# A change to a kernel

A Trainium2 kernel in Tile. Each change is traced through the code before it is run; then its result is given, and at the end why.

## The inputs

From the reference program:

~~~python
kernel_name = 'mk_gnn_preln_d2_gnn_r8_2dc41a'
~~~

The reference program's inputs, by name, type and shape:

~~~text
x: float32 [12500, 128]
src: int32 [400000]
dst: int32 [400000]
edge_attr_42: float32 [400000, 42]
edge_weight: float32 [400000]
node_vec: float32 [12500]
L0_gnn_w_rel1: float32 [10, 128, 128]
L0_gnn_root1: float32 [128, 128]
L0_gnn_b1: float32 [128]
L0_gnn_w_rel2: float32 [10, 128, 128]
L0_gnn_root2: float32 [128, 128]
L0_gnn_b2: float32 [128]
L1_gnn_W_l: float32 [128, 128]
L1_gnn_W_r: float32 [128, 128]
L1_gnn_att: float32 [4, 32]
L1_gnn_bias: float32 [128]
~~~

## The kernel

This version passes the check below. Parts that the changes do not touch are left out, as marked.

~~~python
from contextlib import ExitStack
import concourse.bass as bass
import concourse.tile as tile
from concourse import mybir
from concourse.bass import ds
from concourse.masks import make_identity
from concourse._compat import with_exitstack
F32 = mybir.dt.float32
I32 = mybir.dt.int32
BF16 = mybir.dt.bfloat16
AF = mybir.ActivationFunctionType
OP = mybir.AluOpType
AX = mybir.AxisListType
DRAM = bass.MemoryType.DRAM
PSUM = bass.MemoryType.PSUM
P = 128
J = 25
U = 5
LOW = -1.0e30
# ... lines 20 to 39 left out
):
    nc = tc.nc
    N, D = x.shape
# ... lines 43 to 46 left out
    H, C = att.shape
    assert D == P and H * C == P and N >= P
    G = E // (P * J)
# ... lines 50 to 52 left out
    NP = N + P
    LB = 512
    LM = -(-(G * NW + U) // LB) * LB
    JC = 4
    CHUNKS = [(j, min(JC, J - j)) for j in range(0, J, JC)]
    JH = (J + 1) // 2
    HALVES = [(0, JH), (JH, J - JH)]
    RO = D + 2 * H
    consts = ctx.enter_context(tc.tile_pool(name="consts", bufs=1))
    dram = ctx.enter_context(tc.tile_pool(name="dram", bufs=1, space=DRAM))
# ... lines 63 to 65 left out
    ident = consts.tile([P, P], F32, name="ident")
# ... lines 67 to 70 left out
    pcol = consts.tile([P, 1], F32, name="pcol")
    nc.gpsimd.iota(pcol, pattern=[[0, 1]], base=0, channel_multiplier=1,
                   allow_small_or_imprecise_dtypes=True)
# ... lines 74 to 88 left out
    def normed(pool, xt):
        st = pool.tile([P, nc.vector.BN_STATS_DIM], F32, name="st")
# ... lines 91 to 93 left out
        sd = pool.tile([P, 1], F32, name="sd")
# ... lines 95 to 108 left out
    def transform(load, w_rel, root, b, table, acc, residual):
        with tc.tile_pool(name="tw", bufs=1) as wp, tc.tile_pool(name="tx", bufs=3) as xp, \
                tc.tile_pool(name="tp", bufs=2, space=PSUM) as psum:
# ... lines 112 to 118 left out
            for r in starts:
                hT = load(xp, psum, r)
                ts = xp.tile([P, (R + 1) * D], F32, name="ts")
# ... lines 122 to 147 left out
    edges = ctx.enter_context(tc.tile_pool(name="edges", bufs=1))
    src_i = edges.tile([P, G, J], I32, name="src_i")
    dst_f = edges.tile([P, G, J], F32, name="dst_f")
# ... lines 151 to 156 left out
    def analyse():
        with tc.tile_pool(name="an", bufs=1) as ap, tc.tile_pool(name="anp", bufs=1, space=PSUM) as pp:
# ... lines 159 to 197 left out
            br = ap.tile([1, G + 1], F32, name="br")
# ... lines 199 to 212 left out
            for k, (j0, n) in enumerate(HALVES):
                ch = ap.tile([P, G], F32, name=f"ch{k}")
                nc.vector.tensor_reduce(ch, wide[:, :, j0:j0 + n - 1], AX.X, OP.add)
                nc.vector.tensor_reduce(bad[:, 6 + k:7 + k], ch, AX.X, OP.max)
            nc.vector.tensor_scalar(bad[:, 6:8], bad[:, 6:8], 1.5, None, op0=OP.is_gt)
            worst = ap.tile([P, 1], F32, name="worst")
            nc.vector.tensor_reduce(worst, bad, AX.X, OP.max)
# ... lines 220 to 223 left out
            nc.tensor.matmul(pb[:, 0, :], ones[0:1, :], br[:, :G], start=True, stop=True)
# ... lines 225 to 227 left out
    def first_table():
        with tc.tile_pool(name="vw", bufs=1) as wp, tc.tile_pool(name="vx", bufs=3) as xp, \
                tc.tile_pool(name="vp", bufs=2, space=PSUM) as psum:
# ... lines 231 to 235 left out
            nc.sync.dma_start(b1c, b1.rearrange("(d o) -> d o", o=1))
            nc.sync.dma_start(accT_d[:, NP - P:], zero[:, :P])
            tv = t1_d.rearrange("(n r) d -> n (r d)", r=R)
            for r in starts:
                hT = load_x(xp, psum, r)
                ts = xp.tile([P, R * D], F32, name="ts")
                for k, c in enumerate(range(0, R * D, 512)):
                    n = min(512, R * D - c)
                    ps = psum.tile([P, 512], F32, name="ps")
                    nc.tensor.matmul(ps[:, :n], hT, wall[:, c:c + n], start=True, stop=True)
                    if k % 2:
                        nc.scalar.copy(ts[:, c:c + n], ps[:, :n])
                    else:
                        nc.vector.tensor_copy(ts[:, c:c + n], ps[:, :n])
                pa = psum.tile([P, P], F32, name="pa")
                nc.tensor.matmul(pa, wall[:, R * D:], hT, start=True, stop=True)
                at = xp.tile([P, P], F32, name="at")
                nc.scalar.activation(at, pa, AF.Identity, bias=b1c)
                nc.scalar.dma_start(tv[r:r + P, :], ts)
# ... lines 255 to 260 stand in the diff
            t2_d = sd.tile([NP * R, D], F32, name="t2_d")
# ... lines 262 to 270 stand in the diff
            iotab = sk.tile([P, P], BF16, name="iotab")
            nc.vector.tensor_copy(iotab, iota)
            ecol = sk.tile([P, G], F32, name="ecol")
            nc.vector.tensor_scalar(ecol, eb, pcol, None, op0=OP.is_equal)
            prr = sk.tile([P, G], F32, name="prr")
            nc.vector.tensor_sub(prr, prl, bb)
            nxr = sk.tile([P, G], F32, name="nxr")
# ... lines 278 to 289 stand in the diff
                    th = sq.tile([P, G], F32, name="th")
                    nc.vector.tensor_tensor(th, dst_f[:, :, 0], other, op=OP.is_equal)
                    nc.vector.tensor_mul(th, th, one)
                    pt = sqp.tile([P, P], F32, name="pt")
                    nc.tensor.transpose(pt[:G, :], th, ident)
                    pa = sq.tile([P, P], F32, name="pa")
                    nc.vector.tensor_copy(pa[:G, :], pt[:G, :])
                    nc.scalar.dma_start(pas_d[:, k, :], pa[:G, :])
                    pr = sq.tile([P, P], F32, name="pr")
                    nc.vector.tensor_scalar(pr[:G, :], pt[:G, :], -LOW, LOW, op0=OP.mult, op1=OP.add)
                    nc.scalar.dma_start(pen_d[:, k, :], pr[:G, :])
            def rows_tile(pool, name):
                t = pool.tile([P, D + 1], F32, name=name)
                return t[:, :D], t.bitcast(I32)[0:1, D:]
            def base(cell, g):
                nc.sync.dma_start(cell, dst[g * P * J:g * P * J + 1].rearrange("(o e) -> o e", o=1))
                return nc.sync.value_load(cell, min_val=0, max_val=N - P if g < G - 1 else N)
            def gather(pool, table, ids, n):
                xs = pool.tile([P, J, n], F32, name="xs")
                for j in range(J):
                    nc.gpsimd.indirect_dma_start(
# ... lines 311 to 324 stand in the diff
                def gather_halves(pool, table, ids):
                    xs = []
                    for j0, n in HALVES:
                        x = pool.tile([P, JH, D], F32, name="xs")
                        for j in range(n):
                            nc.gpsimd.indirect_dma_start(
                                out=x[:, j, :], out_offset=None, in_=table,
                                in_offset=bass.IndirectOffsetOnAxis(ap=ids[:, j0 + j:j0 + j + 1], axis=0))
                        xs.append(x)
                    return xs
                def by_slot(pool, g, k):
                    j0, n = HALVES[k]
                    wk = pool.tile([P, 2, JH], F32, name="wk")
                    for c, op in enumerate((OP.is_equal, OP.not_equal)):
                        nc.vector.scalar_tensor_tensor(wk[:, c, :n], dst_f[:, g, j0:j0 + n], dst_f[:, g, j0:j0 + 1],
                                                       w[:, g, j0:j0 + n], op0=op, op1=OP.mult)
                    return wk
                def half_sums(yp, rp, wk, xs, k):
                    n = HALVES[k][1]
                    y = yp.tile([P, 2, JH, D], F32, name="y")
                    nc.vector.tensor_mul(y[:, :, :n, :], xs[:, None, :n, :].to_broadcast([P, 2, n, D]),
                                         wk[:, :, :n, None].to_broadcast([P, 2, n, D]))
                    r = rp.tile([P, 2, D], F32, name="r")
                    nc.vector.tensor_reduce(r, y[:, :, :n, :].rearrange("p c j d -> p c d j"), AX.X, OP.add)
                    return r
                def products(yp, wk, xs, k):
                    n = HALVES[k][1]
                    y = yp.tile([P, 2, D, JH], F32, name="y")
                    for j in range(n):
                        for c in range(2):
                            nc.scalar.activation(y[:, c, :, j], xs[:, j, :], AF.Copy, scale=wk[:, c, j:j + 1])
                    return y
                def product_sums(rp, y, k):
                    n = HALVES[k][1]
                    r = rp.tile([P, 2, D], F32, name="r")
                    nc.vector.tensor_reduce(r, y[:, :, :, :n], AX.X, OP.add)
                    return r
                def one_hots(sp, g):
                    s = sp.tile([P, 4, P], F32, name="s")
# ... lines 364 to 368 left out
                def sums(ps, s, rs, rows):
                    for k in range(2):
                        for c in range(2):
                            a, b = s[:, 2 * k + c, :], rs[k][:, c, :]
                            if not rows:
                                a, b = b, a
                            nc.tensor.matmul(ps, a, b, start=(k == 0 and c == 0), stop=(k == 1 and c == 1),
                                             skip_group_check=True)
                def layer1():
                    with tc.tile_pool(name="fk", bufs=1) as kp, tc.tile_pool(name="fx", bufs=6) as xp, \
                            tc.tile_pool(name="fm", bufs=2) as mp, tc.tile_pool(name="fw", bufs=2) as wp, \
                            tc.tile_pool(name="fs", bufs=2) as sp, tc.tile_pool(name="fy", bufs=2) as yp, \
                            tc.tile_pool(name="fc", bufs=5) as cp, tc.tile_pool(name="fr", bufs=6) as rp, \
                            tc.tile_pool(name="fp", bufs=1, space=PSUM) as p1, \
                            tc.tile_pool(name="fp2", bufs=2, space=PSUM) as p2, \
                            tc.tile_pool(name="fp3", bufs=2, space=PSUM) as p3:
# ... lines 385 to 406 left out
                        def prepare(g, m, ke):
                            z = m[:, :, A0:A0 + R]
                            mx = wp.tile([P, J], F32, name="mx")
                            nc.vector.tensor_reduce(mx, z, AX.X, OP.max)
                            lt = wp.tile([P, J, R], F32, name="lt")
                            nc.vector.tensor_tensor(lt, z, mx[:, :, None].to_broadcast([P, J, R]), op=OP.not_equal)
                            nc.vector.scalar_tensor_tensor(lt, lt, float(R), iotar, op0=OP.mult, op1=OP.add)
                            rel = wp.tile([P, J], F32, name="rel")
                            nc.vector.tensor_reduce(rel, lt, AX.X, OP.min)
                            nc.vector.scalar_tensor_tensor(idx[:, g, :], src_i[:, g, :], float(R), rel,
                                                           op0=OP.mult, op1=OP.add)
                            rh = rp.tile([P, R, J], F32, name="rh")
                            nc.vector.tensor_tensor(rh, iota[:, :R, None].to_broadcast([P, R, J]),
                                                    rel[:, None, :].to_broadcast([P, R, J]), op=OP.is_equal)
                            rm = rp.tile([P, R, J], F32, name="rm")
                            nc.scalar.copy(rm, rh)
                            u = wp.tile([P, R, J], F32, name="u")
                            d = wp.tile([P, R, J], F32, name="d")
                            scan_up(u, ke, rh)
                            scan_down(d, ke, rh, OP.add)
                            pr = p1.tile([R, 2, P], F32, name="pr")
                            nc.tensor.transpose(pr[:, 0, :], u[:, :, J - 1], ident)
                            nc.tensor.transpose(pr[:, 1, :], d[:, :, 0], ident)
                            ro = cp.tile([R, 2, P], F32, name="ro")
                            nc.scalar.copy(ro, pr)
                            return rh, rm, ke, ro
                        def flat(t):
                            return t.rearrange("p r j -> p (r j)")
                        def scan_up(out, keep, data):
                            nc.vector.tensor_tensor_scan(flat(out), keep[:, :R * J], flat(data), 0.0,
                                                         op0=OP.mult, op1=OP.add)
                        def scan_down(out, keep, data, op):
                            nc.vector.tensor_tensor_scan(flat(out)[:, ::-1], keep[:, R * J:0:-1], flat(data)[:, ::-1],
                                                         0.0, op0=OP.mult, op1=op)
# ... lines 441 to 444 left out
                        def inflow(g, rs, ps, before):
                            tr = wp.tile([R, P + 1], F32, name="tr")
                            if g:
                                nc.scalar.copy(tr[:, 0:1], before[:, P:])
                            else:
                                nc.vector.memset(tr[:, 0:1], 0.0)
                            nc.vector.tensor_tensor_scan(tr[:, 1:], ps[g][:, 0, :], rs[g][3][:, 0, :], tr[:, 0:1],
                                                         op0=OP.mult, op1=OP.add)
                            br = wp.tile([R, P + 8], F32, name="br")
                            if g < G - 1:
                                nc.vector.tensor_tensor_scan(br[:, P + 7:P - 1:-1], ps[g + 1][:, 1, 7::-1],
                                                             rs[g + 1][3][:, 1, 7::-1], 0.0, op0=OP.mult, op1=OP.add)
                            else:
                                nc.vector.memset(br[:, P:P + 1], 0.0)
                            nc.vector.tensor_tensor_scan(br[:, P - 1::-1], ps[g][:, 1, ::-1], rs[g][3][:, 1, ::-1],
                                                         br[:, P:P + 1], op0=OP.mult, op1=OP.add)
                            pc = p1.tile([P, 2, R], F32, name="pc")
                            nc.tensor.transpose(pc[:, 0, :], tr[:, :P], ident[:R, :R])
                            nc.tensor.transpose(pc[:, 1, :], br[:, 1:P + 1], ident[:R, :R])
                            io = cp.tile([P, 2, R], F32, name="io")
                            nc.scalar.copy(io, pc)
                            return io, tr
# ... lines 467 to 480 left out
                            at = cp.tile([P, P + 1], F32, name="at")
# ... lines 482 to 501 left out
                        def table(g, hT, xb, b):
                            ts = wp.tile([P, (R + 1) * D], F32, name="ts")
# ... lines 504 to 513 left out
                        ms, rs, ps, ios, xs, pss, nodes, hTs = {}, {}, {}, {}, {}, {}, {}, {}
# ... lines 515 to 517 left out
                        with tc.manual_schedule():
                            for t in range(-4, G + 3):
# ... lines 520 to 550 left out
                                if 0 <= q < G:
# ... lines 552 to 554 left out
                                    xs.pop(q)
                def layer2():
                    with tc.tile_pool(name="hk", bufs=1) as kp, tc.tile_pool(name="hx", bufs=6) as xp, \
                            tc.tile_pool(name="hs", bufs=2) as sp, tc.tile_pool(name="hy", bufs=2) as yp, \
                            tc.tile_pool(name="hc", bufs=4) as cp, \
                            tc.tile_pool(name="hp", bufs=2, space=PSUM) as p2:
                        bob = bcast_row(kp, bias, "bob")
                        wlr = kp.tile([P, XW + D], F32, name="wlr")
                        nc.sync.dma_start(wlr[:, :D], w_l)
                        nc.sync.dma_start(wlr[:, XW:], w_r)
                        attk = kp.tile([P, H], F32, name="attk")
# ... lines 566 to 570 left out
                        pt = p2.tile([P, P], F32, name="ptr")
                        nc.tensor.transpose(pt, wlr[:, :D], ident)
                        wT = kp.tile([P, P], F32, name="wT")
                        nc.vector.tensor_copy(wT, pt)
                        pa = p2.tile([P, 512], F32, name="pt")
                        nc.tensor.matmul(pa[:, :H], wT, attk, start=True, stop=True)
                        nc.vector.tensor_copy(wlr[:, D:XW], pa[:, :H])
                        def load_node(g):
                            ac, cell = rows_tile(cp, "ac")
                            b = base(cell, g)
                            nc.sync.dma_start(ac, acc2_d[g])
                            return ac, b
                        def node(g, sm, ac):
                            x2 = cp.tile([P, D], F32, name="x2")
                            nc.vector.tensor_add(x2, sm, ac)
                            hn = normed(cp, x2)
                            x2b = cp.tile([P, D], F32, name="x2b")
                            nc.vector.tensor_add(x2b, x2, bob)
                            nc.sync.dma_start(x2_d[g], x2b)
                            return hn
                        def table(g, hT, b):
                            pt = p2.tile([P, 512], F32, name="pt")
                            nc.tensor.matmul(pt[:, :XW + D], hT, wlr, start=True, stop=True)
# ... lines 594 to 608 stand in the diff
                                if t < G:
                                    xs[t] = gather_halves(xp, t2_d[:N * R, :], idx[:, t, :])
                                q = t - 2
                                if 0 <= q < G:
                                    nodes[q] = load_node(q)
                                    sms[q] = cp.tile([P, D], F32, name="sm")
                                    nc.scalar.copy(sms[q], pss.pop(q))
                                q = t - 1
                                if 0 <= q < G:
                                    ps = pss[q] = p2.tile([P, D], F32, name="ps")
                                    ss = one_hots(sp, q)
                                    sums(ps, ss, [half_sums(yp, sp, by_slot(p2, q, k), xs[q][k], k) for k in range(2)],
                                         True)
                                    xs.pop(q)
                                    if q:
                                        nc.tensor.matmul(ps[0:1, :], ecol[:, q - 1:q], sms[q - 1],
                                                         start=False, stop=True, skip_group_check=True)
                                q = t - 2
                                if 0 <= q < G:
                                    hns[q] = node(q, sms[q], nodes[q][0])
                                q = t - 3
                                if 0 <= q < G:
                                    hTs[q] = relu_T(cp, p2, hns.pop(q))
                                q = t - 4
                                if 0 <= q < G:
# ... lines 634 to 642 stand in the diff
                nc.sync.dma_start(att8, att.rearrange("(o h) c -> o (h c)", o=1).to_broadcast([P, D]))
                nc.vector.tensor_scalar_mul(att8, att8, 0.8)
                lows = kp.tile([H, 1], F32, name="lows")
# ... lines 646 to 727 stand in the diff
                        nc.vector.tensor_mul(
                            xw[:, :, :, :C], xs[:, j0:j0 + JW, :D].rearrange("p j (h c) -> p j h c", h=H),
                            xw[:, :, :, C:].to_broadcast([P, JW, H, C]))
                        s = sp.tile([P, JW, P], F32, name="s")
                        nc.vector.tensor_tensor(s, iotab[:, None, :].to_broadcast([P, JW, P]),
                                                dst_b[:, g, j0:j0 + JW, None].to_broadcast([P, JW, P]),
# ... lines 734 to 750 stand in the diff
                    if g < G - 1:
# ... lines 752 to 765 stand in the diff
            dram = actx.enter_context(tc.tile_pool(name="adram", bufs=1, space=DRAM))
            acon = actx.enter_context(tc.tile_pool(name="acon", bufs=1))
            ed_d = dram.tile([G, P, 4 * J], I32, name="ed_d")
            acc1_d = dram.tile([NP, D], F32, name="acc1_d")
            w_d = dram.tile([G, P, J], F32, name="w_d")
            lst_d = dram.tile([2, LM], I32, name="lst_d")
            cnt_d = dram.tile([NP, R], F32, name="cnt_d")
            t2_d = dram.tile([N * R, D], F32, name="t2_d")
            acc2_d = dram.tile([NP, D], F32, name="acc2_d")
            xl_d = dram.tile([N, D], F32, name="xl_d")
            xr_d = dram.tile([NP, D], F32, name="xr_d")
            acc3_d = dram.tile([NP, RO], F32, name="acc3_d")
            init3 = acon.tile([P, RO], F32, name="init3")
            nc.vector.memset(init3, 0.0)
            nc.vector.memset(init3[:, D + H:], LOW)
            mt = acon.tile([1, 1], I32, name="mt")
            with tc.tile_pool(name="prep", bufs=1) as prep, tc.tile_pool(name="prepw", bufs=3) as pw, \
                    tc.tile_pool(name="prepp", bufs=2, space=PSUM) as pps:
                ext = prep.tile([P, 2, G], F32, name="ext")
                nc.vector.tensor_reduce(ext[:, 0, :], dst_f, AX.X, OP.min)
                nc.vector.tensor_reduce(ext[:, 1, :], dst_f, AX.X, OP.max)
                lohi = prep.tile([G, 2], F32, name="lohi")
                for k, op in ((0, OP.min), (1, OP.max)):
                    pt = pps.tile([P, P], F32, name="pt")
                    nc.tensor.transpose(pt[:G, :], ext[:, k, :], ident)
                    nc.vector.tensor_reduce(lohi[:, k:k + 1], pt[:G, :], AX.X, op)
                thr = prep.tile([G, NW], F32, name="thr")
                nc.gpsimd.iota(thr, pattern=[[P, NW]], base=0, channel_multiplier=0,
# ... lines 794 to 799 left out
                nc.vector.tensor_reduce(nk, ge, AX.X, OP.add)
                before = prep.tile([G, G], F32, name="before")
                nc.vector.tensor_scalar(before, iota[:G, :G], pcol[:G], None, op0=OP.is_gt)
# ... lines 803 to 807 left out
                pm = pps.tile([P, 2], F32, name="pst")
# ... lines 809 to 832 left out
                for g in range(G):
# ... lines 834 to 836 left out
                    mx = pw.tile([P, J], F32, name="mx")
# ... lines 838 to 854 left out
            def first_sums():
                with tc.tile_pool(name="ew", bufs=3) as wp, tc.tile_pool(name="ep", bufs=2, space=PSUM) as psum:
                    for r in [*starts, NP - P]:
                        at = wp.tile([P, P], F32, name="at")
# ... lines 859 to 868 left out
            def item_loop(load, work):
                end = nc.values_load(mt[0:1, 0:1], min_val=G, max_val=G * NW)
                with tc.tile_pool(name="items", bufs=1) as ip:
                    with tc.For_i(0, end, U) as i:
# ... lines 873 to 884 left out
                        for u in range(U):
                            now = ahead
# ... lines 887 to 893 left out
            def load_targets(pool, g):
                db = pool.tile([P, P, J], I32, name="db")
# ... lines 896 to 901 left out
            def targets_by_node(pool, db, base):
                sid = pool.tile([P, 1], F32, name="sid")
                nc.vector.tensor_add(sid, pcol, base)
                st = pool.tile([P, J, P], F32, name="st")
# ... lines 906 to 912 left out
            def gather(pool, table, ids):
                xs = pool.tile([P, J, D], F32, name="xs")
                for j in range(J):
                    nc.gpsimd.indirect_dma_start(
                        out=xs[:, j, :], out_offset=None, in_=table,
                        in_offset=bass.IndirectOffsetOnAxis(ap=ids[:, j:j + 1], axis=0))
                return xs
# ... lines 920 to 925 left out
            def count_edges():
                with tc.tile_pool(name="cw", bufs=2) as wp, tc.tile_pool(name="cs", bufs=6) as sp, \
                        tc.tile_pool(name="cp", bufs=2, space=PSUM) as psum:
                    def load(g, b):
                        return load_edges(wp, g)
# ... lines 931 to 940 left out
            def rgcn(table, acc, first):
                with tc.tile_pool(name="rw", bufs=2) as wp, tc.tile_pool(name="rs", bufs=6) as sp, \
                        tc.tile_pool(name="rp", bufs=2, space=PSUM) as psum:
                    def load(g, b):
                        ed = load_edges(wp, g)
                        xs = gather(wp, table, ed[:, 0, :])
                        if first:
                            cn = wp.tile([P, R], F32, name="cn")
                            nc.sync.dma_start(cn, cnt_d[ds(b, P), :])
                            return ed, xs, load_targets(wp, g), cn
                        w = wp.tile([P, J], F32, name="w")
                        nc.sync.dma_start(w, w_d[ds(g, 1)].rearrange("g p j -> (g p) j"))
                        return ed, xs, w
                    def weights(g, base, ed, db, cn):
                        st = targets_by_node(wp, db, base)
# ... lines 956 to 958 left out
                        pc = psum.tile([P, J, R], F32, name="pc")
# ... lines 960 to 982 left out
            def gat_tables():
                with tc.tile_pool(name="gw", bufs=1) as wp, tc.tile_pool(name="gx", bufs=3) as xp, \
                        tc.tile_pool(name="gp", bufs=2, space=PSUM) as psum:
# ... lines 986 to 996 left out
                        ts = xp.tile([P, 2 * D], F32, name="ts")
# ... lines 998 to 1001 left out
            def gat():
                with tc.tile_pool(name="aw", bufs=2) as wp, tc.tile_pool(name="ac", bufs=3) as cp, \
                        tc.tile_pool(name="as", bufs=6) as sp, tc.tile_pool(name="ak", bufs=1) as kp, \
                        tc.tile_pool(name="ap", bufs=2, space=PSUM) as psum:
# ... lines 1006 to 1011 left out
                    def load(g, b):
                        ed = load_edges(wp, g)
                        xs = gather(wp, xl_d, ed[:, 1, :])
                        db = load_targets(wp, g)
                        xr = wp.tile([P, D], F32, name="xr")
                        nc.sync.dma_start(xr, xr_d[ds(b, P), :])
                        return ed, xs, db, xr
# ... lines 1019 to 1025 left out
                            pz = psum.tile([P, JC, P], F32, name="pz")
# ... lines 1027 to 1031 left out
                            zs = cp.tile([P, JC, P], F32, name="zs")
                            nc.scalar.mul(zs[:, :n, :], pz[:, :n, :], 0.2)
                            nc.vector.tensor_max(lz[:, j0:j0 + n, :], pz[:, :n, :], zs[:, :n, :])
                            mk = cp.tile([P, JC, P], F32, name="mk")
# ... lines 1036 to 1062 left out
                        po = psum.tile([P, D + H], F32, name="po")
# ... lines 1064 to 1081 left out
            def finish():
                with tc.tile_pool(name="fw", bufs=1) as wp, tc.tile_pool(name="fx", bufs=3) as xp:
                    bb = bcast_row(wp, bias, "bb")
                    for r in starts:
                        xt = xp.tile([P, D], F32, name="xt")
                        nc.sync.dma_start(xt, acc2_d[r:r + P, :])
                        ac = xp.tile([P, RO], F32, name="ac")
                        nc.sync.dma_start(ac, acc3_d[r:r + P, :])
                        dn = xp.tile([P, H], F32, name="dn")
                        nc.vector.tensor_scalar_add(dn, ac[:, D:D + H], 1e-16)
                        nc.vector.reciprocal(dn, dn)
                        o = xp.tile([P, D], F32, name="o")
                        nc.vector.tensor_mul(o.rearrange("p (h c) -> p h c", h=H),
                                             ac[:, :D].rearrange("p (h c) -> p h c", h=H),
                                             dn[:, :, None].to_broadcast([P, H, C]))
                        nc.vector.tensor_add(o, o, bb)
                        nc.vector.tensor_add(o, o, xt)
                        nc.scalar.dma_start(out[r:r + P, :], o)
# ... lines 1100 to 1116 left out
def kernel(**inputs):
# ... lines 1118 to 1124 left out
    for name in _INS:
        a = _np.ascontiguousarray(inputs[name])
        arrays[f"in_{name}_dram"] = a
        args.append(nc.dram_tensor(f"in_{name}_dram", a.shape, _mybir.dt.from_np(a.dtype), kind="ExternalInput").ap())
# ... lines 1129 to 1134 left out
~~~

## The check

Each version is built for the chip and then run in the instruction-level simulator with its race detector on. The run must end, and the outputs must be finite and agree with the reference within bounds. A version can fail by a data race, a semaphore race, a deadlock, NaN or inf, wrong values, a read of memory that it has not written, or a refusal by the build. The simulator fills memory that was never written with NaN and refuses most reads of bytes that still belong to an earlier tile. Tile gives a tile its slot at its first write; tiles of one tag take their slots in the order in which the code first writes them, while other ready work may be reordered; a deadlock over slots is found when the kernel is built.

## Change 1, to the kernel above

~~~diff
--- before.py
+++ after.py
@@ -255,6 +255,7 @@
                 nc.sync.dma_start(accT_d[:, r:r + P], at)
     def sorted_edges():
         JW = 5
+        JP = 7
         AW = C + 1
         XW = D + H
         with tc.tile_pool(name="sd", bufs=1, space=DRAM) as sd, tc.tile_pool(name="sk", bufs=1) as sk:
@@ -262,9 +263,9 @@
             acc2_d = sd.tile([G, P, D], F32, name="acc2_d")
             x2_d = sd.tile([G, P, D], F32, name="x2_d")
             xl_d = sd.tile([NP, XW], F32, name="xl_d")
-            xr_d = sd.tile([NP, 3 * D], BF16, name="xr_d")
+            xr_d = sd.tile([NP, D], F32, name="xr_d")
             o_d = sd.tile([NP, D], F32, name="o_d")
-            drow_d = sd.tile([G, J, P], BF16, name="drow_d")
+            drow_d = sd.tile([G, 4, P], BF16, name="drow_d")
             pas_d = sd.tile([G, 2, P], F32, name="pas_d")
             pen_d = sd.tile([G, 2, P], F32, name="pen_d")
             t2v = t2_d.rearrange("(n r) d -> n (r d)", r=R)
@@ -278,12 +279,12 @@
             nc.vector.tensor_sub(nxr, nxf, bb)
             nc.vector.tensor_sub(dst_f, dst_f, bb[:, :, None].to_broadcast([P, G, J]))
             with tc.tile_pool(name="sq", bufs=3) as sq, tc.tile_pool(name="sqp", bufs=2, space=PSUM) as sqp:
-                for j in range(J):
+                for k, j in enumerate((0, JH - 1, JH, J - 1)):
                     pt = sqp.tile([P, P], F32, name="pt")
                     nc.tensor.transpose(pt[:G, :], dst_f[:, :, j], ident)
                     dr = sq.tile([P, P], BF16, name="dr")
                     nc.vector.tensor_copy(dr[:G, :], pt[:G, :])
-                    nc.scalar.dma_start(drow_d[:, j, :], dr[:G, :])
+                    nc.scalar.dma_start(drow_d[:, k, :], dr[:G, :])
                 one = sq.tile([P, G], F32, name="one")
                 nc.vector.tensor_tensor(one, dst_f[:, :, 0], dst_f[:, :, J - 1], op=OP.is_equal)
                 for k, other in enumerate((prr, nxr)):
@@ -311,14 +312,6 @@
                         out=xs[:, j, :], out_offset=None, in_=table,
                         in_offset=bass.IndirectOffsetOnAxis(ap=ids[:, j:j + 1], axis=0))
                 return xs
-            def load_rows(pool, g):
-                db = pool.tile([P, J * P], BF16, name="db")
-                nc.sync.dma_start(db, drow_d[g:g + 1].rearrange("o j p -> o (j p)").to_broadcast([P, J * P]))
-                return db
-            def by_node(pool, db):
-                st = pool.tile([P, J, P], BF16, name="st")
-                nc.vector.tensor_scalar(st.rearrange("q j p -> q (j p)"), db, pcol, None, op0=OP.is_equal)
-                return st
             with tc.tile_pool(name="mid", bufs=1) as mid:
                 idx = mid.tile([P, G, J], I32, name="idx")
                 w = mid.tile([P, G, J], F32, name="w")
@@ -594,15 +587,7 @@
                             ts = cp.tile([P, XW + D], F32, name="ts")
                             nc.scalar.copy(ts, pt[:, :XW + D])
                             nc.sync.dma_start(xl_d[ds(b, P), :], ts[:, :XW])
-                            xr = ts[:, XW:]
-                            xp3 = cp.tile([P, 3, D], BF16, name="xp3")
-                            for k in range(3):
-                                nc.scalar.copy(xp3[:, k, :], xr)
-                                if k < 2:
-                                    rest = cp.tile([P, D], F32, name=f"rest{k}")
-                                    nc.vector.tensor_sub(rest, xr, xp3[:, k, :])
-                                    xr = rest
-                            nc.sync.dma_start(xr_d[ds(b, P), :], xp3.rearrange("p k d -> p (k d)"))
+                            nc.sync.dma_start(xr_d[ds(b, P), :], ts[:, XW:])
                         xs, nodes, hns, hTs, pss, sms = {}, {}, {}, {}, {}, {}
                         with tc.manual_schedule():
                             for t in range(G + 4):
@@ -634,9 +619,10 @@
                                     table(q, hTs.pop(q), nodes.pop(q)[1])
                 layer1()
                 layer2()
-            with tc.tile_pool(name="gk", bufs=1) as kp, tc.tile_pool(name="gx", bufs=4) as xp, \
+            PARTS = [(j0 + a, min(JP, n - a), k) for k, (j0, n) in enumerate(HALVES) for a in range(0, n, JP)]
+            with tc.tile_pool(name="gk", bufs=1) as kp, tc.tile_pool(name="gx", bufs=5) as xp, \
                     tc.tile_pool(name="gw", bufs=2) as wp, tc.tile_pool(name="gs", bufs=3) as sp, \
-                    tc.tile_pool(name="gc", bufs=4) as cp, \
+                    tc.tile_pool(name="gc", bufs=4) as cp, tc.tile_pool(name="gn", bufs=6) as np_, \
                     tc.tile_pool(name="gp", bufs=1, space=PSUM) as p1, \
                     tc.tile_pool(name="gp2", bufs=2, space=PSUM) as p2:
                 att8 = kp.tile([P, D], F32, name="att8")
@@ -646,82 +632,104 @@
                 nc.vector.memset(lows, LOW)
                 dst_b = kp.tile([P, G, J], BF16, name="dst_b")
                 nc.scalar.copy(dst_b, dst_f)
-                pm = kp.tile([P, G, J + 1], BF16, name="pm")
+                pm = kp.tile([P, G, J], BF16, name="pm")
                 nc.vector.memset(pm, LOW)
-                nc.vector.tensor_tensor(pm[:, :, 1:J], dst_b[:, :, 1:], dst_b[:, :, :J - 1], op=OP.not_equal)
-                nc.vector.tensor_scalar_mul(pm[:, :, 1:J], pm[:, :, 1:J], LOW)
-                mf = kp.tile([P, G, J], BF16, name="mf")
-                ml = kp.tile([P, G, J], BF16, name="ml")
-                for m, other in ((mf, prr), (ml, nxr)):
-                    nc.vector.tensor_tensor(m, dst_f, other[:, :, None].to_broadcast([P, G, J]), op=OP.not_equal)
-                    nc.vector.tensor_scalar_mul(m, m, LOW)
-                def scores(g, before):
-                    xs = gather(xp, xl_d[:N, :], src_i[:, g, :], XW)
-                    xrt = wp.tile([P, 3 * D + 2], BF16, name="xr")
-                    b = base(xrt.bitcast(I32)[0:1, 3 * D // 2:], g)
-                    nc.sync.dma_start(xrt[:, :3 * D], xr_d[ds(b, P), :])
-                    xr = xrt[:, :3 * D].rearrange("p (k d) -> p k d", k=3)
-                    pen = cp.tile([H, 2, P], F32, name="pen")
+                nc.vector.tensor_tensor(pm[:, :, 1:], dst_b[:, :, 1:], dst_b[:, :, :J - 1], op=OP.not_equal)
+                nc.vector.tensor_scalar_mul(pm[:, :, 1:], pm[:, :, 1:], LOW)
+                ends = []
+                for k, (j, other) in enumerate(((0, prr), (J - 1, nxr))):
+                    e = kp.tile([P, G], F32, name=f"ends{k}")
+                    nc.vector.tensor_tensor(e, dst_f[:, :, j], other, op=OP.not_equal)
+                    nc.vector.tensor_scalar_mul(e, e, LOW)
+                    ends.append((e, j))
+                def flat(t):
+                    return t.rearrange("p h j -> p (h j)")
+                def scan_up(out, pen, data):
+                    nc.vector.tensor_tensor_scan(flat(out), pen[:, :H * J], flat(data), LOW, op0=OP.add, op1=OP.max)
+                def scan_down(out, pen, data):
+                    nc.vector.tensor_tensor_scan(flat(out)[:, ::-1], pen[:, H * J:0:-1], flat(data)[:, ::-1], LOW,
+                                                 op0=OP.add, op1=OP.max)
+                def load(g):
+                    t = np_.tile([P, D + 1], F32, name="xr")
+                    b = base(t.bitcast(I32)[0:1, D:], g)
+                    nc.sync.dma_start(t[:, :D], xr_d[ds(b, P), :])
+                    db = wp.tile([P, 4, P], BF16, name="db")
+                    nc.sync.dma_start(db, drow_d[g:g + 1].to_broadcast([P, 4, P]))
+                    pen = np_.tile([H, 2, P], F32, name="pen")
                     nc.sync.dma_start(pen, pen_d[g:g + 1].to_broadcast([H, 2, P]))
-                    st = by_node(wp, load_rows(wp, g))
-                    sc = cp.tile([P, H, J], F32, name="sc")
-                    for j0, n in CHUNKS:
-                        pz = p2.tile([P, JC, P], F32, name="pz")
-                        nc.tensor.matmul(pz[:, :n, :], ident, xs[:, j0:j0 + n, :D], start=True, stop=False,
-                                         skip_group_check=True)
-                        for j in range(n):
-                            for k in range(3):
-                                nc.tensor.matmul(pz[:, j, :], st[:, j0 + j, :], xr[:, k, :], start=False,
-                                                 stop=(k == 2), skip_group_check=True)
-                        lr = sp.tile([P, JC, P], F32, name="lr")
-                        nc.scalar.activation(lr[:, :n, :], pz[:, :n, :], AF.Relu)
-                        nc.vector.tensor_mul(lr[:, :n, :], lr[:, :n, :],
-                                             att8[:, None, :].to_broadcast([P, n, P]))
-                        nc.vector.tensor_reduce(sc[:, :, j0:j0 + n].rearrange("p h j -> p j h"),
-                                                lr[:, :n, :].rearrange("p j (h c) -> p j h c", h=H), AX.X, OP.add)
+                    return t[:, :D], db, pen, b
+                def prepare(g, xr, db):
+                    st = wp.tile([P, 4, P], F32, name="st")
+                    nc.vector.tensor_scalar(st, db, pcol, None, op0=OP.is_equal)
+                    mk = wp.tile([P, J], F32, name="mk")
+                    for j0, n in HALVES:
+                        nc.vector.tensor_scalar(mk[:, j0:j0 + n], dst_f[:, g, j0:j0 + n], dst_f[:, g, j0:j0 + 1], None,
+                                                op0=OP.not_equal)
+                    pk = cp.tile([P, H + 1, J], F32, name="pk")
+                    nc.scalar.copy(pk, pm[:, g, None, :].to_broadcast([P, H + 1, J]))
+                    xn = p1.tile([P, 4, D], F32, name="xn")
+                    for k in range(4):
+                        nc.tensor.matmul(xn[:, k, :], st[:, k, :], xr, start=True, stop=True)
+                    return xn, mk.bitcast(I32), flat(pk)
+                def first_xr(xn, part):
+                    j0, n, k = part
+                    z = p2.tile([P, JP, D], F32, name="z")
+                    nc.scalar.copy(z[:, :n, :], xn[:, 2 * k, None, :].to_broadcast([P, n, D]))
+                    return z
+                def scores(z, xs, xn, mk, sc, part):
+                    j0, n, k = part
+                    z = z[:, :n, :]
+                    nc.vector.copy_predicated(z, mk[:, j0:j0 + n, None].to_broadcast([P, n, D]),
+                                              xn[:, 2 * k + 1, None, :].to_broadcast([P, n, D]))
+                    nc.vector.tensor_add(z, xs[:, j0:j0 + n, :D], z)
+                    lr = sp.tile([P, JP, D], F32, name="lr")
+                    nc.vector.scalar_tensor_tensor(lr[:, :n, :], z, 0.0, att8[:, None, :].to_broadcast([P, n, D]),
+                                                   op0=OP.max, op1=OP.mult)
+                    nc.vector.tensor_reduce(sc[:, :, j0:j0 + n].rearrange("p h j -> p j h"),
+                                            lr[:, :n, :].rearrange("p j (h c) -> p j h c", h=H), AX.X, OP.add)
+                def maxima(xs, sc, pk):
                     nc.vector.tensor_add(sc, sc, xs[:, :, D:].rearrange("p j h -> p h j"))
-                    up = cp.tile([P, H, J], F32, name="up")
-                    dn = cp.tile([P, H, J], F32, name="dn")
-                    for h in range(H):
-                        nc.vector.tensor_tensor_scan(up[:, h, :], pm[:, g, :J], sc[:, h, :], LOW,
-                                                     op0=OP.add, op1=OP.max)
-                        nc.vector.tensor_tensor_scan(dn[:, h, ::-1], pm[:, g, :0:-1], sc[:, h, ::-1], LOW,
-                                                     op0=OP.add, op1=OP.max)
-                    pr = p1.tile([H, 2, P], F32, name="pr")
+                    sm = cp.tile([P, H, J], F32, name="sm")
+                    nc.scalar.copy(sm, sc)
+                    up = wp.tile([P, H, J], F32, name="up")
+                    scan_up(up, pk, sc)
+                    dn = wp.tile([P, H, J], F32, name="dn")
+                    scan_down(dn, pk, sc)
+                    pr = p1.tile([P, 2 * P], F32, name="px")[:H, :].rearrange("h (k p) -> h k p", k=2)
                     nc.tensor.transpose(pr[:, 0, :], up[:, :, J - 1], ident)
                     nc.tensor.transpose(pr[:, 1, :], dn[:, :, 0], ident)
                     ro = cp.tile([H, 2, P], F32, name="ro")
                     nc.scalar.copy(ro, pr)
-                    tr = cp.tile([H, P + 1], F32, name="tr")
+                    return sm, ro
+                def inflow(g, ros, pens, before):
+                    tr = wp.tile([H, P + 1], F32, name="tr")
                     nc.scalar.copy(tr[:, 0:1], before[:, P:] if g else lows)
-                    nc.vector.tensor_tensor_scan(tr[:, 1:], pen[:, 0, :], ro[:, 0, :], tr[:, 0:1],
+                    nc.vector.tensor_tensor_scan(tr[:, 1:], pens[g][:, 0, :], ros[g][:, 0, :], tr[:, 0:1],
                                                  op0=OP.add, op1=OP.max)
-                    fn = cp.tile([H, 8], F32, name="fn")
-                    nc.vector.tensor_tensor_scan(fn[:, ::-1], pen[:, 1, 7::-1], ro[:, 1, 7::-1], LOW,
-                                                 op0=OP.add, op1=OP.max)
-                    return xs, sc, up, dn, pen, ro, tr, fn
-                def rows(g, now, after, before):
-                    xs, sc, up, dn, pen, ro, tr, _ = now
-                    x2, cell = rows_tile(cp, "x2")
-                    nc.sync.dma_start(x2, x2_d[g])
-                    b = base(cell, g)
-                    br = cp.tile([H, P + 1], F32, name="br")
-                    nc.scalar.copy(br[:, P:], lows if after is None else after[-1][:, 0:1])
-                    nc.vector.tensor_tensor_scan(br[:, P - 1::-1], pen[:, 1, ::-1], ro[:, 1, ::-1], br[:, P:],
-                                                 op0=OP.add, op1=OP.max)
-                    pc = p1.tile([P, 2, H], F32, name="pc")
+                    br = wp.tile([H, P + 8], F32, name="br")
+                    if g < G - 1:
+                        nc.vector.tensor_tensor_scan(br[:, P + 7:P - 1:-1], pens[g + 1][:, 1, 7::-1],
+                                                     ros[g + 1][:, 1, 7::-1], LOW, op0=OP.add, op1=OP.max)
+                    else:
+                        nc.scalar.copy(br[:, P:P + 1], lows)
+                    nc.vector.tensor_tensor_scan(br[:, P - 1::-1], pens[g][:, 1, ::-1], ros[g][:, 1, ::-1],
+                                                 br[:, P:P + 1], op0=OP.add, op1=OP.max)
+                    pc = p1.tile([P, 2 * P], F32, name="px")[:, :2 * H].rearrange("p (k h) -> p k h", k=2)
                     nc.tensor.transpose(pc[:, 0, :], tr[:, :P], ident[:H, :H])
-                    nc.tensor.transpose(pc[:, 1, :], br[:, 1:], ident[:H, :H])
-                    io = cp.tile([P, 2, H], F32, name="io")
+                    nc.tensor.transpose(pc[:, 1, :], br[:, 1:P + 1], ident[:H, :H])
+                    io = wp.tile([P, 2, H], F32, name="io")
                     nc.scalar.copy(io, pc)
-                    mx = cp.tile([P, H, J], F32, name="mx")
-                    nc.vector.tensor_max(mx, up, dn)
-                    for k, m in enumerate((mf, ml)):
-                        for h in range(H):
-                            nc.vector.scalar_tensor_tensor(mx[:, h, :], m[:, g, :], io[:, k, h:h + 1], mx[:, h, :],
-                                                           op0=OP.add, op1=OP.max)
+                    return io, tr
+                def less_maxima(g, sc, sm, io, pk):
+                    for k, (e, j) in enumerate(ends):
+                        nc.vector.scalar_tensor_tensor(sm[:, :, j], io[:, k, :], e[:, g:g + 1], sm[:, :, j],
+                                                       op0=OP.add, op1=OP.max)
+                    up = wp.tile([P, H, J], F32, name="up")
+                    scan_up(up, pk, sm)
+                    mx = wp.tile([P, H, J], F32, name="dn")
+                    scan_down(mx, pk, up)
                     nc.vector.tensor_sub(sc, sc, mx)
-                    po = p2.tile([P, H * AW], F32, name="po")
+                def sums(g, xs, sc, po, before):
                     for j0 in range(0, J, JW):
                         xw = sp.tile([P, JW, H, AW], F32, name="xw")
                         nc.scalar.activation(xw[:, :, :, C], sc[:, :, j0:j0 + JW].rearrange("p h j -> p j h"), AF.Exp)
@@ -734,17 +742,16 @@
                                                 op=OP.is_equal)
                         for j in range(JW):
                             nc.tensor.matmul(po, s[:, j, :], xw[:, j].rearrange("p h a -> p (h a)"),
-                                             start=(j0 + j == 0), stop=(j0 + j == J - 1),
-                                             skip_group_check=True)
+                                             start=(j0 + j == 0), stop=(j0 + j == J - 1), skip_group_check=True)
                     if g:
                         nc.tensor.matmul(po[0:1, :], ecol[:, g - 1:g], before, start=False, stop=True,
                                          skip_group_check=True)
-                    sm = cp.tile([P, H, AW], F32, name="sm")
-                    nc.scalar.copy(sm.rearrange("p h a -> p (h a)"), po)
-                    rd = cp.tile([P, H, 1], F32, name="rd")
+                def finish(g, sm, x2, b):
+                    sm = sm.rearrange("p (h a) -> p h a", h=H)
+                    rd = wp.tile([P, H, 1], F32, name="rd")
                     nc.vector.tensor_scalar_add(rd, sm[:, :, C:], 1e-16)
                     nc.vector.reciprocal(rd, rd)
-                    o = cp.tile([P, D], F32, name="o")
+                    o = wp.tile([P, D], F32, name="o")
                     nc.vector.tensor_mul(o.rearrange("p (h c) -> p h c", h=H), sm[:, :, :C],
                                          rd.to_broadcast([P, H, C]))
                     nc.vector.tensor_add(o, o, x2)
@@ -752,14 +759,51 @@
                         nc.sync.dma_start(out[ds(b, P), :], o)
                     if g >= G - 2:
                         nc.sync.dma_start(o_d[ds(b, P), :], o)
-                    return sm.rearrange("p h a -> p (h a)")
-                l = {}
-                sm = None
-                for g in range(G + 1):
-                    if g < G:
-                        l[g] = scores(g, l[g - 1][6] if g else None)
-                    if g:
-                        sm = rows(g - 1, l[g - 1], l[g] if g < G else None, sm)
+                xs, xn, xr, dbs, bs, pens, scs, sms, ros, pks, x2s, pos, sums_of = ({} for _ in range(13))
+                tr = None
+                with tc.manual_schedule():
+                    for t in range(G + 4):
+                        if t < G:
+                            xs[t] = gather(xp, xl_d[:N, :], src_i[:, t, :], XW)
+                            xr[t], dbs[t], pens[t], bs[t] = load(t)
+                        q = t - 3
+                        if 0 <= q < G:
+                            x2s[q] = cp.tile([P, D], F32, name="x2")
+                            nc.sync.dma_start(x2s[q], x2_d[q])
+                        q = t - 4
+                        if 0 <= q < G:
+                            sums_of[q] = cp.tile([P, H * AW], F32, name="su")
+                            nc.scalar.copy(sums_of[q], pos.pop(q))
+                        q = t - 1
+                        if 0 <= q < G:
+                            scs[q] = cp.tile([P, H, J], F32, name="sc")
+                            zs = [first_xr(xn[q][0], p) for p in PARTS[:2]]
+                        q = t - 3
+                        if 0 <= q < G:
+                            io, tr = inflow(q, ros, pens, tr)
+                        q = t - 1
+                        if 0 <= q < G:
+                            for i, p in enumerate(PARTS[:2]):
+                                scores(zs[i], xs[q], *xn[q][:2], scs[q], p)
+                                zs.append(first_xr(xn[q][0], PARTS[2 + i]))
+                        q = t - 4
+                        if 0 <= q < G:
+                            finish(q, sums_of[q], x2s.pop(q), bs.pop(q))
+                        q = t - 3
+                        if 0 <= q < G:
+                            less_maxima(q, scs[q], sms.pop(q), io, pks.pop(q))
+                        q = t - 1
+                        if 0 <= q < G:
+                            for i, p in enumerate(PARTS[2:]):
+                                scores(zs[2 + i], xs[q], *xn[q][:2], scs[q], p)
+                            pks[q] = xn.pop(q)[2]
+                            sms[q], ros[q] = maxima(xs[q], scs[q], pks[q])
+                        if t < G:
+                            xn[t] = prepare(t, xr.pop(t), dbs.pop(t))
+                        q = t - 3
+                        if 0 <= q < G:
+                            pos[q] = p1.tile([P, H * AW], F32, name="po")
+                            sums(q, xs.pop(q), scs.pop(q), pos[q], sums_of.pop(q - 1, None))
                 nc.sync.dma_start(out[N - P:N, :], o_d[N - P:N, :])
     def any_edges():
         with ExitStack() as actx:
~~~

### Trace

1. The diff, in its order.
 - `JP = 7` is added. `xr_d` becomes `[NP, D]` F32 and `drow_d` becomes `[G, 4, P]`.
 - The `drow_d` fill keeps slots 0, JH-1, JH and J-1. `load_rows` and `by_node` go.
 - layer2 `table` stores `ts[:, XW:]` in place of three BF16 pieces.
 - The pools become xp 5, `np_` 6, p1 tags xn, px and po, and p2 tag z. `pm` loses a column. `mf` and `ml` become the two-entry list `ends`.
 - `scores` and `rows` are split into stages run under `tc.manual_schedule()`, for t from 0 to G+3.

2. Who writes the rows that `load` reads? `xr_d[ds(b, P), :]` is written in layer2 by `nc.sync.dma_start(xr_d[ds(b, P), :], ts[:, XW:])`. `ts` is `[P, XW + D]`, so the slice is `[P, D]` F32 and matches. `load` uses the same `base` cell, `dst[g * P * J]`, so it reads the P rows that group g wrote or a later group rewrote. The rows end at most at N+P = NP. Nothing unwritten is read.

3. Are the four one-hots the right ones? JH = (25+1)//2 = 13, so HALVES is (0,13),(13,12) and the stored slots are 0, 12, 13, 24. `st[q,k,p]` is 1 where `dst[p, g, j_k]` equals q, so `xn[p,k]` is the `xr` row of that slot's target. Half 0 takes `xn[:,0]` and, where `mk` is set, `xn[:,1]`. That covers a half with at most one change of target. The analysis guards this: it sums `wide[:, :, j0:j0 + n - 1]` and flags anything above 1.5. The values agree. BF16 `db` only carries targets relative to `bb`, as the removed path did.

4. PARTS by hand: half 0 gives (0,7,0),(7,6,0); half 1 gives (13,7,1),(20,5,1). There are four parts covering slots 0 to 24. `zs` starts with two and gains two, so `zs[2 + i]` exists. The tuple unpack has 13 names against `range(13)`.

5. PSUM: xn is 4·128·4 = 2048 bytes, one bank. px is 1024 bytes, one bank. po is one bank. z is 7·128·4 = 3584 bytes, padded to two banks, twice. The sum is 3 + 4 = 7 of 8; the layer pools and `sqp` have closed by then. Each matmul stays in one bank: `xn[:, k, :]` is 512 bytes. Four `start=True` matmuls share the xn bank, but the PSUM page of the Trainium skill says the flag clears bits and not data, and none of the four accumulates.

6. Vector operands. Does any instruction take two PSUM inputs, where the second would read as zeros? `copy_predicated` has its mask in SBUF and its data `xn` in PSUM. `tensor_add(z, xs, z)` has one of each. `scalar_tensor_tensor` reads z in PSUM and `att8` in SBUF. PSUM writes are F32. `mk` holds 1.0 or 0.0, nonzero exactly where true once bitcast. One PSUM input each.

7. Bank collision on xn: the Scalar engine's `first_xr` for part 2 reads `xn[:, 2]` while Vector may run `copy_predicated` on `xn[:, 1]` for part 1. The Trainium skill's PSUM page counts two reads in one bank as a collision. Both are accesses to one tile, and the framework serialises any same-bank pair of two engines within a tensor. That closes it.

8. Slots, in iteration t.
 - z: slots 0 and 1 are filled for parts 0 and 1. `scores(zs[0])` precedes the part 2 copy and `scores(zs[1])` the part 3 copy, so both releases come earlier in program order.
 - xn, one slot: written in `prepare(t)` at the end of t, last read in the second `scores` loop of t+1, before `prepare(t+1)`.
 - po, one slot: `sums` ends iteration q+3, `nc.scalar.copy(sums_of[q], pos.pop(q))` opens q+4, and the next `sums` ends q+4.
 - px, one slot: `inflow` copies to `io` before `maxima` writes, and `maxima` copies to `ro`.
 - xs: lives t to t+3, with 5 slots. pen: t to t+3, with 6. pk: t to t+3, with 4; `less_maxima(t-3)` comes before `prepare(t)`.
 - sc and sm: q+1 to q+3, with 4. ro: q+1 to q+3, with 4.
 - mk: two iterations, with 2; its previous tenant is finished. tr: read as `before` one iteration later, with 2.
 No waiter depends on a later instruction.

9. Does `inflow` read group g+1 early? At t, g = t-3 needs `ros[t-2]`, made by `maxima` in iteration t-1, and `pens[t-2]`, loaded at t-2. For g = G-1 the else branch fills `br[:, P:P+1]` from `lows`. `br[:, P + 7:P - 1:-1]` writes columns P+7 down to P, eight of them, against `7::-1`, also eight. The next scan writes P-1 down to 0, and the transposes read `tr[:, :P]` and `br[:, 1:P + 1]`, all written.

10. Flattened scans: `pk` is `[P, H+1, J]` with LOW at every j = 0. `scan_up` resets at each head. `scan_down` at element i uses pen i+1: at i = H·J-1 that is H·J, the first column of the extra block, LOW. At i = J-1 it is pen J, also LOW. Heads do not mix. State takes a max with the data at every step, so LOW does not pile up to infinity.

11. `less_maxima`: slot 0 takes the incoming forward maximum when its target equals `prr`, slot J-1 the backward one for `nxr`. A forward then backward scan gives every slot its whole segment maximum, as the removed `mf`/`ml` form did. `sm` is a copy, so `sc` stays intact for the subtraction.

12. `sums` adds `sums_of[q-1]`, set in the same iteration from po and not altered by `finish`, which writes rd and o and stores o to `out` or `o_d`. At g = 0 it is unused. The t range ends at G+3, so q = t-4 reaches G-1 and `finish` runs for every group.

13. Python names: the second `sums` rebinds the first, but `layer1()` and `layer2()` have already been called. Whether left-out lines 364 to 368 of `one_hots` touch the removed helpers cannot be seen. SBUF: xp grows by one gather tile, while wp loses the two 6400-byte tags and cp loses several; the total does not clearly grow.

14. No fault follows from the printed lines. The riskiest access is the single-slot xn, read by Scalar and Vector from one bank; same-bank serialisation and the place of `prepare` after the last `scores` close it. The forecast is that the version passes, with remaining doubt on the two-bank z tile and on the predicated copy's operand rules.

Verdict before the run: it passes the check (chance of passing: 79 in 100).

### Result

The version passed the check. It also gave the right result on a Trainium2 chip.

## Why change 1 passed

A near version deadlocked:

~~~text
DeadlockException: Deadlock detected!
Tile pk_48000 (needed by I-48001, InstTensorCopy from kernel.py::669) is waiting for a slot of tag 'pk' (without tag= or offset=, a tile's tag is its name) of pool 'gw' (bufs=2); all of that tag's slots are held by pk_47710, pk_47855.
Tile xs_48449 (needed by I-48452, InstDMACopy from kernel.py::311) is waiting for a slot of tag 'xs' (without tag= or offset=, a tile's tag is its name) of pool 'gx' (bufs=5); all of that tag's slots are held by xs_47613, xs_47717, xs_47862, xs_48007, xs_48223.
If the tiles on a line above must be live at the same time, raise bufs= for their tag or give some of them another tag.
[cut]
~~~

From that version to this one:

~~~diff
--- before.py
+++ after.py
@@ -666,5 +666,5 @@
                         nc.vector.tensor_scalar(mk[:, j0:j0 + n], dst_f[:, g, j0:j0 + n], dst_f[:, g, j0:j0 + 1], None,
                                                 op0=OP.not_equal)
-                    pk = wp.tile([P, H + 1, J], F32, name="pk")
+                    pk = cp.tile([P, H + 1, J], F32, name="pk")
                     nc.scalar.copy(pk, pm[:, g, None, :].to_broadcast([P, H + 1, J]))
                     xn = p1.tile([P, 4, D], F32, name="xn")
~~~

The place where this could most easily break is the number of slots behind `pk`. `prepare(t)` writes it, `maxima` reads it in iteration t+1, and `less_maxima` last reads it in iteration t+3. Because `less_maxima(q, ...)` for q = t-3 stands before `prepare(t, ...)`, three tiles are live at `prepare(t)`: t-2, t-1 and the new one. `pk = cp.tile([P, H + 1, J], F32, name="pk")` draws on pool `gc`, which has 4 slots.

The near version took `pk` from `wp`, pool `gw`, and the message prints `bufs=2`. Its third tile, `pk_48000`, needed by the copy I-48001, finds both slots held by `pk_47710` and `pk_47855`. By the printed order these are likely groups 2, 0 and 1. Group 0's slot is freed only after `less_maxima` in iteration 3, which the code writes after `prepare(2)`. Under `tc.manual_schedule()` that later read evidently did not come forward.

The message's `xs` line likely follows from this: five tiles are held, and group 0's is released by `sums` in iteration 3, behind the same stop. `gx` with 5 slots covers the four tiles, t-3 to t, live at a gather.

The deciding rule, that a tile waits while its tag's slots are all held, comes from the message; the count of three comes from the code.

The trace in hindsight. The forecast was right. Step 8 decided it: "pk: t to t+3, with 4; `less_maxima(t-3)` comes before `prepare(t)`" is the lifetime on which the near version deadlocked. The recount gives three live tiles against 4 slots. Step 14 named the single-slot `xn` as riskiest, while the run shows `pk` as the narrow place.

The pass settles the doubts of steps 13 and 14: the two-bank `z` tile, the operands of `copy_predicated`, the space total that step 13 left unformed, and the left-out lines of `one_hots`. Step 3 rested partly on left-out lines for the meaning of `wide`. The chip run, reported separately, also gave the right result.

To carry over. When a loop is split into stages under a manual schedule, count for each tag the iterations from first write to last read, and compare the tiles live at the next write with the `bufs` of the pool it is drawn from.
